# A change to a kernel

A Trainium2 kernel in Tile for eight cores. Each change is traced through the code before it is run; then its result is given, and at the end why.

## The inputs

From the reference program:

~~~python
kernel_name = 'mk_cond_resid_d2_seqx_r4_352840'
~~~

The reference program's inputs, by name, type and shape, before any split over the cores:

~~~text
x: bfloat16 [4, 512, 512]
fside_BxSx1_0: bfloat16 [4, 512, 1]
cond_2048: bfloat16 [4, 512]
L1_cond_ada_w: bfloat16 [512, 3072]
L1_cond_ada_b: bfloat16 [3072]
L1_cond_qkv_w: bfloat16 [512, 6144]
L1_cond_qkv_b: bfloat16 [6144]
L1_cond_out_w: bfloat16 [2048, 512]
L1_cond_out_b: bfloat16 [512]
L1_cond_ffn_w1: bfloat16 [512, 2048]
L1_cond_ffn_b1: bfloat16 [2048]
L1_cond_ffn_w2: bfloat16 [2048, 512]
L1_cond_ffn_b2: bfloat16 [512]
~~~

## The kernel

This version passes the check below.

~~~python
from concourse import mybir
import concourse.bass as bass
from concourse.libnrt import PhysicalAddress, logical_to_physical_core_id, get_dma_mask_from_physical
dt = mybir.dt
F32, BF, I32 = dt.float32, dt.bfloat16, dt.int32
A = mybir.AluOpType
ACT = mybir.ActivationFunctionType
X = mybir.AxisListType.X
POOL, SP, DVE, ACTE, PE = (getattr(mybir.EngineType, n) for n in ("Pool", "SP", "DVE", "Activation", "PE"))
H = 8
SCALE = 128.0 ** -0.5
BIG = -3.0e38
K_TOP = 5120.0
NK = 64
NT = 16
KUP = 45.0
HALF = 30.0
WARM1, WARM2 = 5, 9
GEL = 0.64
EST = 4.744 / 512.0 ** 3
def input_shard_spec():
    b = ("core_a", "core_b")
    return {
        "x": (b, None, None),
        "fside_BxSx1_0": (b, None, None),
        "cond_2048": (b, None),
        "L1_cond_out_w": ("hbm", None),
    }
def _peer(arm, r):
    lg = arm.logical - arm.logical % 8 + r
    ph = logical_to_physical_core_id(lg, arm.node_id_4, trn_type="TRN2")
    pa = PhysicalAddress.from_phys(ph)
    return dict(pid=pa.pnc, routing_id=pa.rid, dma_engine_mask=get_dma_mask_from_physical(arm.pa.phys, ph))
def kernel(tc, ins, outs):
    nc = tc.nc
    out = outs[0]
    ins = {k: t[tuple(slice(None) for _ in t.shape)] for k, t in ins.items()}
    from contextlib import ExitStack
    with ExitStack() as es:
        pool = es.enter_context(tc.sbuf_pool(name="sb", bufs=1))
        wk = es.enter_context(tc.sbuf_pool(name="wk", bufs=3))
        psS = es.enter_context(tc.psum_pool(name="psS", bufs=2))
        psT = es.enter_context(tc.psum_pool(name="psT", bufs=2))
        psO = es.enter_context(tc.psum_pool(name="psO", bufs=2))
        psQ = es.enter_context(tc.psum_pool(name="psQ", bufs=2))
        recv = pool.tile([128, 2, 512], BF, name="recv")
        al = pool.tile([128, 2, 8, 512], BF, name="al")
        xb = pool.tile([128, 4, 512], BF, name="xb")
        vec8 = pool.tile([16, 128], BF, name="vec8")
        vec = pool.tile([64, 128], BF, name="vec")
        rows = pool.tile([128, 4, 512], BF, name="rows")
        tb = pool.tile([128, 512], BF, name="tb")
        wada = pool.tile([128, 4, 3072], BF, name="wada")
        wqkv = pool.tile([128, 4, 3, 1024], BF, name="wqkv")
        wo = pool.tile([128, 8, 512], BF, name="wo")
        w1 = pool.tile([128, 4, 2048], BF, name="w1")
        w2 = pool.tile([128, 16, 512], BF, name="w2")
        x_in = ins["x"][0]
        fs = ins["fside_BxSx1_0"].flatten().rearrange("(j p) -> j p", p=128)
        qw = ins["L1_cond_qkv_w"].rearrange("(k p) (t n) -> p k t n", p=128, t=3)
        qb = ins["L1_cond_qkv_b"].rearrange("(t h p) -> t h p", t=3, p=128)
        ab = ins["L1_cond_ada_b"].rearrange("(r p) -> r p", p=128)
        wa = ins["L1_cond_ada_w"].rearrange("(k p) n -> p k n", p=128)
        for arm in tc.SwitchCoreId([SP], n=128):
            hf = arm.logical % 2
            o0, o1 = hf * 256, (1 - hf) * 256
            nc.sync.dma_start(out=xb[:, 0:2, :], in_=x_in[o0:o0 + 256].rearrange("(j p) m -> p j m", p=128))
            nc.sync.dma_start(out=xb[:, 2:4, :], in_=x_in[o1:o1 + 256].rearrange("(j p) m -> p j m", p=128))
            nc.sync.dma_start(out=vec8[0:2, :], in_=fs[hf * 2:hf * 2 + 2])
            nc.sync.dma_start(out=vec8[2:4, :], in_=fs[2 - hf * 2:4 - hf * 2])
            nc.sync.dma_start(out=vec8[4:8, :], in_=ins["cond_2048"].flatten().rearrange("(j p) -> j p", p=128))
            nc.sync.dma_start(out=vec8[8:16, :], in_=ab[0:8])
            nc.sync.dma_start(out=tb[:], in_=ins["cond_2048"][0].partition_broadcast(128))
            nc.sync.dma_start(out=wada[:, :, 0:1024], in_=wa[:, :, 0:1024])
            for t in (2, 0, 1):
                nc.sync.dma_start(out=wqkv[:, :, t, :], in_=qw[:, :, t, hf * 1024:hf * 1024 + 1024])
            for t in (0, 2):
                nc.sync.dma_start(out=vec[t * 8:t * 8 + 8, :], in_=qb[t, hf * 8:hf * 8 + 8])
            nc.sync.dma_start(out=vec[8:16, :], in_=ab[12:20])
            nc.sync.dma_start(out=vec[24:40, :], in_=ins["L1_cond_ffn_b1"].rearrange("(r p) -> r p", p=128))
            nc.sync.dma_start(out=wada[:, :, 1024:3072], in_=wa[:, :, 1024:3072])
            nc.sync.dma_start(out=rows[:, 0, :], in_=ab[8:12].flatten().partition_broadcast(128))
            nc.sync.dma_start(out=rows[:, 1, :], in_=ab[20:24].flatten().partition_broadcast(128))
            nc.sync.dma_start(out=rows[:, 2, :], in_=ins["L1_cond_out_b"].partition_broadcast(128))
            nc.sync.dma_start(out=rows[:, 3, :], in_=ins["L1_cond_ffn_b2"].partition_broadcast(128))
            nc.sync.dma_start(out=w2[:], in_=ins["L1_cond_ffn_w2"].rearrange("(k p) n -> p k n", p=128))
            nc.sync.dma_start(out=wo[:], in_=ins["L1_cond_out_w"].rearrange("(h p) n -> p h n", p=128))
            nc.sync.dma_start(out=w1[:], in_=ins["L1_cond_ffn_w1"].rearrange("(k p) n -> p k n", p=128))
        onesf = pool.tile([128, 128], F32, name="onesf")
        onesb = pool.tile([128, 128], BF, name="onesb")
        ident = pool.tile([128, 128], BF, name="ident")
        nc.vector.memset(onesb[:], 1.0)
        nc.vector.memset(onesf[:], 1.0)
        nc.gpsimd.affine_select(out=ident[:], in_=onesb[:], pattern=[[-1, 128]], compare_op=A.is_equal, fill=0.0, base=0, channel_multiplier=1)
        iot = pool.tile([128, NK], F32, name="iot")
        ioti = pool.tile([128, NK], I32, name="ioti")
        nc.gpsimd.iota(ioti[:], pattern=[[1, NK]], base=1, channel_multiplier=0)
        nc.gpsimd.tensor_copy(iot[:], ioti[:])
        cst = pool.tile([128, 4], F32, name="cst")
        nc.vector.memset(cst[:, 0:1], 1e-6)
        nc.vector.memset(cst[:, 1:2], -0.5)
        nc.vector.memset(cst[:, 2:3], K_TOP - 131072.0 - 0.5)
        nc.scalar.preload_act_table_set("natural_log_exp_and_others")
        wz = pool.tile([128, 512], BF, name="wz")
        nc.vector.memset(wz[:], 0.0)
        own = pool.tile([128, 2], F32, name="own")
        for arm in tc.SwitchCoreId([POOL], n=128):
            for h in range(2):
                nc.gpsimd.memset(own[:, h:h + 1], BIG if arm.logical % 2 == h else 0.0)
        ms = es.enter_context(ExitStack())
        ms.enter_context(tc.manual_schedule(engines={DVE, ACTE, PE}))
        sm = pool.tile([128, 44], F32, name="sm")
        Z, cn, nmx = sm[:, 0:4], sm[:, 4:8], sm[:, 8:12]
        (thb, tha, nthb, hi, ssum, ssum2, st, st2, hi2, Rk, base, m1, lo1, m2, tau, e1, e2, e3) = (sm[:, i:i + 1] for i in range(12, 30))
        abst = sm[:, 30:32]
        ss = sm[:, 36:39]
        dum = psS.tile([128, 512], F32, name="dum", tag="s")
        def keep_warm(n):
            for _ in range(n):
                nc.tensor.matmul(dum[:], ident[:], wz[:], start=True, stop=True)
        pv = psO.tile([128, 16], BF, name="pv", tag="o")
        sf = pool.tile([128, 16], F32, name="sf")
        v8 = pool.tile([128, 4], BF, name="v8")
        condT = v8[:]
        E = pool.tile([128, 4, 512], F32, name="E", tag="t0")
        adj = pool.tile([128, 4, 512], F32, name="adj", tag="t1")
        kk = pool.tile([128, 2, 4, 512], BF, name="kk", tag="t4")
        mk = pool.tile([128, 2, 4, 512], BF, name="mk", tag="t5")
        z = pool.tile([128, 4, 512], F32, name="z", tag="t6")
        mh = pool.tile([128, 2, 2, 256], BF, name="mh")
        mq = pool.tile([128, 2, 2, 128], BF, name="mq")
        nm0 = pool.tile([128, 4], F32, name="nm0")
        th = pool.tile([128, 1], F32, name="th")
        G = pool.tile([128, NK], F32, name="G")
        def rowmax(g):
            J = slice(2 * g, 2 * g + 2)
            nc.vector.tensor_tensor(mh[:, g], xb[:, J, 0:256], xb[:, J, 256:512], A.max)
            nc.vector.tensor_tensor(mq[:, g], mh[:, g, :, 0:128], mh[:, g, :, 128:256], A.max)
            nc.vector.tensor_reduce(nmx[:, J], mq[:, g], X, A.max, negate=True)
            for j in (2 * g, 2 * g + 1):
                nc.scalar.activation(E[:, j, :], xb[:, j, :], ACT.Exp, bias=nmx[:, j:j + 1], accum_out=Z[:, j:j + 1])
        def adjrow(j):
            nc.vector.scalar_tensor_tensor(adj[:, j, :], E[:, j, :], cn[:, j:j + 1], tb[:], A.mult, A.mult)
        pcol = psO.tile([128, 1], F32, name="pcol", tag="o")
        def count(j):
            nc.vector.tensor_scalar(mk[:, 0, j, :], adj[:, j, :], th[:], None, A.is_ge)
            for c in range(4):
                nc.tensor.matmul(pcol[:], mk[:, 0, j, c * 128:c * 128 + 128], onesb[:, 0:1], start=(j + c == 0), stop=(j + c == 6))
        def mean0(j):
            xc = wk.tile([128, 512], BF, name="xc", tag="p")
            nc.scalar.activation(xc[:], xb[:, j, :], ACT.Copy, scale=-1.0 / 512, accum_out=nm0[:, j:j + 1])
        rowmax(0)
        nc.tensor.transpose(pv[:], vec8[:], ident[0:16, 0:16])
        nc.vector.tensor_copy(sf[:], pv[:])
        nc.vector.tensor_copy(v8[:], sf[:, 4:8])
        nc.vector.tensor_reduce(abst, sf[:, 0:8].rearrange("p (a b) -> p a b", a=2), X, A.add, apply_absolute_value=True)
        pe = psO.tile([128, 2], F32, name="pe", tag="o")
        nc.tensor.matmul(pe[:], onesf[:], abst, start=True, stop=True)
        rowmax(1)
        for arm in tc.SwitchCoreId([POOL], n=128):
            for j in range(4):
                c = ((j + 2 * (arm.logical % 2)) % 4) * 128
                nc.gpsimd.affine_select(out=E[:, j, c:c + 128], in_=E[:, j, c:c + 128], pattern=[[-1, 128]], compare_op=A.not_equal, fill=0.0, base=0, channel_multiplier=1)
        nc.gpsimd.tensor_tensor(E[:, 3, :], E[:, 3, :], tb[:], A.mult)
        nc.vector.reciprocal(cn[:, 0:2], Z[:, 0:2])
        nc.vector.tensor_tensor(cn[:, 0:2], cn[:, 0:2], sf[:, 0:2], A.mult)
        adjrow(0)
        nc.vector.reciprocal(cn[:, 2:4], Z[:, 2:4])
        adjrow(1)
        nc.vector.tensor_tensor(cn[:, 2:4], cn[:, 2:4], sf[:, 2:4], A.mult)
        pes = sm[:, 32:34]
        nc.vector.tensor_copy(pes, pe[:])
        adjrow(2)
        nc.vector.tensor_scalar(th[:], pes[:, 0:1], pes[:, 1:2], EST, A.mult, A.mult)
        mean0(0)
        nc.scalar.activation(adj[:, 3, :], E[:, 3, :], ACT.Copy, scale=cn[:, 3:4])
        nc.gpsimd.tensor_scalar(thb, th[:], GEL / K_TOP, None, A.mult)
        nc.gpsimd.tensor_scalar(tha, th[:], 1.0 - (K_TOP - KUP) * GEL / K_TOP, None, A.mult)
        nc.gpsimd.tensor_scalar(nthb, thb, -1.0, None, A.mult)
        nc.gpsimd.tensor_scalar(st, thb, 2.0 * HALF / NK, None, A.mult)
        nc.gpsimd.tensor_scalar(st2, st, 1.0 / NK, None, A.mult)
        nc.gpsimd.tensor_scalar(G[:], iot[:], st, None, A.mult)
        ada = pool.tile([128, 16], F32, name="ada")
        pas = pool.tile([128, 16], F32, name="pas")
        shb = pool.tile([128, 8], BF, name="shb")
        def cond_cols(i0):
            pa = psS.tile([128, 8], F32, name="pa", tag="s")
            for i in range(8):
                col = (i + i0 * 3 // 2) * 128
                for k in range(4):
                    nc.tensor.matmul(pa[:, i:i + 1], wada[:, k, col:col + 128], condT[:, k:k + 1], start=(k == 0), stop=(k == 3))
            return pa
        pa0 = cond_cols(0)
        nc.scalar.activation(pas[:, 0:8], pa0[:], ACT.Copy)
        nc.gpsimd.tensor_tensor(ada[:, 0:8], pas[:, 0:8], sf[:, 8:16], A.add)
        nc.gpsimd.tensor_scalar(ada[:, 4:8], ada[:, 4:8], 1.0, None, A.add)
        nc.gpsimd.tensor_copy(shb[:, 0:4], ada[:, 0:4])
        count(0)
        count(1)
        count(2)
        count(3)
        for j in range(1, 4):
            mean0(j)
        ccol = pool.tile([128, 1], BF, name="ccol")
        nc.vector.tensor_copy(ccol[:], pcol[:])
        pc = psO.tile([128, 1], F32, name="pc", tag="o")
        nc.tensor.matmul(pc[:], onesb[:], ccol[:], start=True, stop=True)
        nc.vector.tensor_scalar(hi, pc[:], thb, tha, A.mult, A.add)
        pbq = psT.tile([128, 16], F32, name="pbq", tag="t")
        pbs = pool.tile([128, 16], F32, name="pbs")
        def shifted(t, o):
            for h in range(8):
                for k in range(4):
                    nc.tensor.matmul(pbq[:, o + h:o + h + 1], wqkv[:, k, t, h * 128:h * 128 + 128], shb[:, k:k + 1], start=(k == 0), stop=(k == 3))
        shifted(2, 8)
        keep_warm(WARM1)
        for i, J in enumerate((slice(3, 4), slice(2, 3), slice(0, 2))):
            nc.scalar.activation(kk[:, 1, J, :], adj[:, J, :], ACT.Sign, scale=-1.0, bias=hi, accum_out=ss[:, i:i + 1])
        c24 = pool.tile([128, 24], F32, name="c24")
        c8 = pool.tile([128, 8], F32, name="c8")
        nc.vector.scalar_tensor_tensor(z[:, 0:2, :], adj[:, 0:2, :], hi, adj[:, 0:2, :], A.is_lt, A.mult)
        for j in (3, 2):
            nc.gpsimd.tensor_tensor(z[:, j, :], kk[:, 1, j, :], adj[:, j, :], A.mult)
        nc.gpsimd.tensor_scalar(hi2, thb, -(HALF + 0.5), hi, A.mult, A.add)
        nc.vector.max(c24[:, 0:8], z[:, 0:2, :])
        nc.vector.max(c24[:, 8:16], z[:, 3, :])
        nc.vector.max(c24[:, 16:24], z[:, 2, :])
        nc.vector.max(c8[:], c24[:])
        T = pool.tile([128, 2, NK], F32, name="T")
        cmp = pool.tile([128, 2, 8, NK], BF, name="cmp")
        pf = psO.tile([128, 1], F32, name="pf", tag="o")
        for i in range(3):
            nc.tensor.matmul(pf[:], onesf[:], ss[:, i:i + 1], start=(i == 0), stop=(i == 2))
        nc.scalar.activation(Rk, pf[:], ACT.Identity, scale=0.5, bias=cst[:, 2:3])
        nc.scalar.activation(base, Rk, ACT.Identity, scale=nthb, bias=hi2)
        nc.scalar.activation(T[:, 0, :], G[:], ACT.Identity, bias=base)
        nc.gpsimd.tensor_scalar(e1, Rk, 0.0, None, A.is_lt)
        nc.gpsimd.tensor_scalar(e2, hi, 0.0, None, A.is_le)
        nc.gpsimd.tensor_tensor(e2, e1, e2, A.add)
        shifted(0, 0)
        nc.scalar.activation(pbs[:], pbq[:], ACT.Copy)
        for k in range(4):
            nc.scalar.activation(wqkv[:, k, 2, :], wqkv[:, k, 2, :], ACT.Copy, scale=ada[:, 4 + k:5 + k])
        bad8 = pool.tile([128, 1], BF, name="bad8")
        badi = pool.tile([128, 1], I32, name="badi")
        pb8 = psQ.tile([128, 1], F32, name="pb8", tag="q")
        for rd, (mm, nlo, stp, off) in enumerate(((m1, lo1, st, base), (m2, tau, st2, lo1))):
            pk = psO.tile([128, NK], F32, name="pk", tag="o")
            nc.vector.tensor_tensor(cmp[:, rd], T[:, rd, :].unsqueeze(1).to_broadcast([128, 8, NK]), c8[:].unsqueeze(2).to_broadcast([128, 8, NK]), A.is_le)
            for i in range(8):
                nc.tensor.matmul(pk[:], onesb[:], cmp[:, rd, i, :], start=(i == 0), stop=(i == 7))
            for k in (2 * rd, 2 * rd + 1):
                nc.vector.tensor_scalar(wqkv[:, k, 0, :], wqkv[:, k, 0, :], ada[:, 4 + k:5 + k], None, A.mult)
            if rd == 1:
                nc.vector.tensor_scalar(e3, m1, 0.5, e2, A.is_lt, A.add)
                nc.vector.tensor_tensor(bad8[:], c8[:, 7:8], lo1, A.is_ge)
                nc.tensor.matmul(pb8[:], onesb[:], bad8[:], start=True, stop=True)
            jk = wk.tile([128, NK], BF, name="jk", tag="jk")
            nc.vector.tensor_scalar(jk[:], pk[:], Rk, None, A.is_ge, A.add, accum_out=mm)
            nc.vector.tensor_scalar(nlo, mm, stp, off, A.mult, A.add)
            if rd == 0:
                nc.vector.tensor_scalar(T[:, 1, :], iot[:], st2, lo1, A.mult, A.add)
        nc.vector.tensor_scalar(badi[:], pb8[:], e3, 0.5, A.add, A.is_gt)
        for k in range(4):
            nc.gpsimd.tensor_scalar(wqkv[:, k, 1, :], wqkv[:, k, 1, :], ada[:, 4 + k:5 + k], 1.0, A.mult, A.mult)
        keep_warm(WARM2)
        xp = pool.tile([128, 4, 512], F32, name="xp")
        lnw = pool.tile([128, 4, 8], F32, name="lnw")
        def mask(j):
            nc.vector.scalar_tensor_tensor(xp[:, j, :], adj[:, j, :], tau, xb[:, j, :], A.is_ge, A.add, accum_out=lnw[:, j, 0:1])
        mask(0)
        rv = nc.values_load(badi[0:1, 0:1], engines=[DVE], min_val=0, max_val=1)
        xw = pool.tile([128, 4, 32], F32, name="xw")
        wv = pool.tile([128, 8], F32, name="wv")
        with tc.If(rv), tc.tile_critical(name="slow_topk"):
            V, D = nc.vector, nc.vector.drain
            lo_, t_, s_ = (wv[:, i:i + 1] for i in range(3))
            xa, xt, xg, xx = (xw[:, i, :] for i in range(4))
            dneg = z[:, 0, 0:256].rearrange("p (h c) -> p h c", h=2)
            def quads(op):
                D()
                V.transpose(xt, xa)
                D()
                V.tensor_reduce(t_, xt, X, op)
                D()
                for q in range(4):
                    V.tensor_copy(xg[0:32, q:q + 1], wv[32 * q:32 * q + 32, 1:2])
                D()
                V.tensor_reduce(wv[0:32, 1:2], xg[0:32, 0:4], X, op)
                D()
            def spread(n, op, dst):
                V.tensor_copy(xt[0:32, :], wv[0:32, 1:2].to_broadcast([32, 32]))
                D()
                V.transpose(xx[0:32, :], xt[0:32, :])
                D()
                V.tensor_reduce(wv[0:32, 3:4], xx[0:32, 0:n], X, op)
                D()
                for q in range(4):
                    V.tensor_copy(wv[32 * q:32 * q + 32, dst:dst + 1], wv[0:32, 3:4])
                D()
            V.memset(xw[:], 0.0)
            D()
            for h in range(2):
                V.tensor_scalar(dneg[:, h, :], ident[:], own[:, h:h + 1], None, A.mult)
            V.tensor_reduce(xa[:, 0:1], adj[:].rearrange("p a b -> p (a b)"), X, A.max, apply_absolute_value=True)
            quads(A.max)
            spread(32, A.max, 4)
            for h in range(2):
                for j in range(4):
                    c = ((j + 2 * h) % 4) * 128
                    V.tensor_tensor(adj[:, j, c:c + 128], adj[:, j, c:c + 128], dneg[:, h, :], A.add)
                D()
            V.tensor_scalar(lo_, wv[:, 4:5], -1.0, None, A.mult)
            V.tensor_scalar(s_, wv[:, 4:5], 2.001 / NT, None, A.mult)
            D()
            with V.Fori(0, 9):
                V.tensor_scalar(T[:, 0, 0:NT], iot[:, 0:NT], 1.0, s_, A.subtract, A.mult)
                D()
                V.tensor_scalar(T[:, 0, 0:NT], T[:, 0, 0:NT], lo_, None, A.add)
                D()
                for k in range(NT):
                    V.tensor_scalar(mk[:, k % 2], adj[:], T[:, 0, k:k + 1], None, A.is_ge, A.add, accum_out=xa[:, k:k + 1])
                    if k % 2:
                        D()
                quads(A.add)
                V.tensor_scalar(wv[0:32, 1:2], wv[0:32, 1:2], K_TOP, None, A.is_ge)
                D()
                spread(NT, A.add, 5)
                V.tensor_scalar(wv[:, 5:6], wv[:, 5:6], 1.0, s_, A.subtract, A.mult)
                D()
                V.tensor_tensor(lo_, lo_, wv[:, 5:6], A.add)
                V.tensor_scalar(s_, s_, 1.0 / NT, None, A.mult)
                D()
            V.tensor_copy(tau, lo_)
            D()
            mask(0)
        def biases():
            pv2 = psT.tile([128, 40], BF, name="pv2", tag="t")
            nc.tensor.transpose(pv2[:], vec[0:40, :], ident[0:40, 0:40])
            nc.scalar.activation(bias[:], pv2[:], ACT.Copy)
            nc.gpsimd.tensor_tensor(bias[:, 0:8], bias[:, 0:8], pbs[:, 0:8], A.add)
            nc.gpsimd.tensor_tensor(bias[:, 16:24], bias[:, 16:24], pbs[:, 8:16], A.add)
        bias = pool.tile([128, 40], F32, name="bias")
        gate = pool.tile([128, 2, 512], BF, name="gate")
        gb = pool.tile([128, 2, 512], F32, name="gb")
        condB = pool.tile([128, 4, 128], BF, name="condB")
        nc.gpsimd.tensor_copy(condB[:], condT.unsqueeze(2).to_broadcast([128, 4, 128]))
        def gates():
            for g in range(2):
                pg = psQ.tile([128, 512], F32, name="pg", tag="q")
                for k in range(4):
                    nc.tensor.matmul(pg[:], condB[:, k, :], wada[:, k, 1024 + g * 1536:1536 + g * 1536], start=(k == 0), stop=(k == 3))
                nc.vector.tensor_tensor(gate[:, g, :], pg[:], rows[:, g, :], A.add)
                nc.gpsimd.tensor_tensor(gb[:, g, :], rows[:, 2 + g, :], gate[:, g, :], A.mult)
        def fold2(h):
            nc.vector.tensor_tensor(w2[:, h, :], w2[:, h, :], gate[:, 1, :], A.mult)
        x1T = pool.tile([128, 4, 512], BF, name="x1T", tag="t3")
        v = pool.tile([128, 4, 1024], BF, name="v", tag="t4")
        def stats(j):
            L = [lnw[:, j, i:i + 1] for i in range(8)]
            sq = wk.tile([128, 512], BF, name="sq", tag="p")
            nc.scalar.activation(sq[:], xp[:, j, :], ACT.Square, bias=nm0[:, j:j + 1], accum_out=L[1])
            nc.gpsimd.tensor_scalar(L[2], L[0], 1.0 / 512, None, A.mult)
            nc.vector.tensor_scalar(L[3], L[0], 1.0 / 512, nm0[:, j:j + 1], A.mult, A.add)
            nc.vector.scalar_tensor_tensor(L[4], L[3], L[3], cst[:, 0:1], A.mult, A.subtract, reverse1=True)
            nc.scalar.activation(L[5], L[1], ACT.Ln, scale=1.0 / 512, bias=L[4])
            nc.scalar.activation(L[6], L[5], ACT.Exp, scale=-0.5)
        def xhat(j):
            xh = wk.tile([128, 512], BF, name="xh", tag="xh")
            nc.vector.tensor_scalar(xh[:], xp[:, j, :], lnw[:, j, 2:3], lnw[:, j, 6:7], A.subtract, A.mult)
            pt = psT.tile([128, 4, 128], BF, name="pt", tag="t")
            for k in range(4):
                nc.tensor.transpose(pt[:, k, :], xh[:, k * 128:k * 128 + 128], ident[:])
            return pt
        def evac(j, pt):
            nc.vector.tensor_copy(x1T[:, :, j * 128:j * 128 + 128], pt[:])
        def values(j):
            for g in range(2):
                pq = psQ.tile([128, 512], F32, name="pq", tag="q")
                for k in range(4):
                    nc.tensor.matmul(pq[:], x1T[:, k, j * 128:j * 128 + 128], wqkv[:, k, 2, g * 512:g * 512 + 512], start=(k == 0), stop=(k == 3))
                if g and j > 1:
                    nc.vector.tensor_copy(v[:, j, g * 512:g * 512 + 512], pq[:])
                else:
                    nc.scalar.activation(v[:, j, g * 512:g * 512 + 512], pq[:], ACT.Copy)
        stats(0)
        mask(1)
        stats(1)
        p0 = xhat(0)
        mask(2)
        stats(2)
        evac(0, p0)
        p1 = xhat(1)
        mask(3)
        stats(3)
        values(0)
        evac(1, p1)
        p2 = xhat(2)
        values(1)
        evac(2, p2)
        p3 = xhat(3)
        values(2)
        evac(3, p3)
        values(3)
        ms.close()
        biases()
        qT = pool.tile([128, H, 512], BF, name="qT", tag="t6")
        kT = pool.tile([128, H, 512], BF, name="kT", tag="t5")
        aT = pool.tile([128, H, 512], BF, name="aT", tag="t1")
        def qk(h):
            for t, dst in ((0, qT), (1, kT)):
                pq = psQ.tile([128, 512], F32, name="pq", tag="q")
                for k in range(4):
                    nc.tensor.matmul(pq[:], wqkv[:, k, t, h * 128:h * 128 + 128], x1T[:, k, :], start=(k == 0), stop=(k == 3))
                if t == 0:
                    nc.scalar.activation(dst[:, h, :], pq[:], ACT.Identity, bias=bias[:, h:h + 1])
                else:
                    nc.scalar.activation(dst[:, h, :], pq[:], ACT.Copy, scale=SCALE)
        def attn(j, h):
            s = psS.tile([128, 512], F32, name="s", tag="s")
            nc.tensor.matmul(s[:], qT[:, h, j * 128:j * 128 + 128], kT[:, h, :], start=True, stop=True)
            nm = wk.tile([128, 3], F32, name="nm", tag="nm")
            nc.vector.tensor_reduce(nm[:, 0:1], s[:], X, A.max, negate=True)
            p = wk.tile([128, 512], BF, name="p", tag="p")
            nc.scalar.activation(p[:], s[:], ACT.Exp, bias=nm[:, 0:1], accum_out=nm[:, 1:2])
            nc.vector.reciprocal(nm[:, 2:3], nm[:, 1:2])
            pn = wk.tile([128, 512], BF, name="pn", tag="pn")
            nc.gpsimd.tensor_scalar(pn[:], p[:], nm[:, 2:3], 1.0, A.mult, A.mult)
            pt = psT.tile([128, 4, 128], BF, name="ptp", tag="t")
            for c in range(4):
                nc.tensor.transpose(pt[:, c, :], pn[:, c * 128:c * 128 + 128], ident[:])
            pT = wk.tile([128, 4, 128], BF, name="pT", tag="pT")
            nc.vector.tensor_copy(pT[:], pt[:])
            o = psO.tile([128, 128], F32, name="o", tag="o")
            for c in range(4):
                nc.tensor.matmul(o[:], v[:, c, h * 128:h * 128 + 128], pT[:, c, :], start=(c == 0), stop=(c == 3))
            nc.scalar.activation(aT[:, h, j * 128:j * 128 + 128], o[:], ACT.Identity, bias=bias[:, 16 + h:17 + h])
        cc = es.enter_context(tc.collective(replica_groups=[list(range(8))], shared_outs=[recv[:], al[:]], sems=5))
        snd = pool.tile([128, 2, 512], BF, name="snd")
        xs = pool.tile([128, 2, 512], F32, name="xs")
        xr = pool.tile([128, 2, 512], F32, name="xr")
        qk(0)
        pa1 = cond_cols(8)
        nc.scalar.activation(pas[:, 8:16], pa1[:], ACT.Copy)
        nc.gpsimd.tensor_tensor(ada[:, 8:16], pas[:, 8:16], bias[:, 8:16], A.add)
        nc.gpsimd.tensor_scalar(ada[:, 12:16], ada[:, 12:16], 1.0, None, A.add)
        gates()
        for j in range(2):
            nc.gpsimd.tensor_tensor(xs[:, j, :], xp[:, j, :], gb[:, 0, :], A.add)
            nc.gpsimd.tensor_tensor(xr[:, j, :], xp[:, j, :], gb[:, 1, :], A.add)
            nc.gpsimd.tensor_scalar(nm0[:, j:j + 1], lnw[:, j, 2:3], -1.0, None, A.mult)
        for h in range(H):
            if h + 1 < H:
                qk(h + 1)
            for j in (2, 3, 0, 1):
                attn(j, h)
            nc.vector.tensor_tensor(wo[:, h, :], wo[:, h, :], gate[:, 0, :], A.mult)
            if 0 < h < 7:
                fold2(h - 1)
        for j in range(2):
            po = psQ.tile([128, 512], F32, name="po", tag="q")
            for h in range(H):
                nc.tensor.matmul(po[:], aT[:, h, 256 + j * 128:384 + j * 128], wo[:, h, :], start=(h == 0), stop=(h == 7))
            if j:
                nc.vector.tensor_copy(snd[:, j, :], po[:])
            else:
                nc.scalar.activation(snd[:, j, :], po[:], ACT.Copy)
            for arm in tc.SwitchCoreId([POOL], n=128):
                pr = _peer(arm, (arm.logical % 8) ^ 1)
                cc.remote_dma(recv[:, j, :], snd[:, j, :], remote_sem=cc.sems[4 * j], **pr)
        for j in range(2):
            cc.wait_inc(cc.sems[4 * j], 16, acquire=[recv[:, j, :]])
        late = pool.tile([128, 2, 1024], BF, name="late", tag="t5")
        x2T = late[:, 0, :].rearrange("p (k t) -> p k t", k=4)
        y = late[:, 1, :].rearrange("p (j m) -> p j m", j=2)
        x2 = pool.tile([128, 2, 512], F32, name="x2", tag="t3")
        hT = pool.tile([128, 16, 256], BF, name="hT", tag="t0")
        mv = pool.tile([128, 2, 8], F32, name="mv")
        def own_out(j):
            po = psQ.tile([128, 512], F32, name="po2", tag="q")
            for h in range(H):
                nc.tensor.matmul(po[:], aT[:, h, j * 128:j * 128 + 128], wo[:, h, :], start=(h == 0), stop=False)
            nc.tensor.matmul(po[:], ident[:], recv[:, j, :], start=False, stop=True)
            return po
        def post_sum(j, po):
            L = [mv[:, j, i:i + 1] for i in range(8)]
            nc.vector.scalar_tensor_tensor(x2[:, j, :], po[:], 1.0, xs[:, j, :], A.mult, A.add, accum_out=L[0])
            sq = wk.tile([128, 512], BF, name="sq2", tag="p")
            nc.scalar.activation(sq[:], x2[:, j, :], ACT.Square, bias=nm0[:, j:j + 1], accum_out=L[1])
            nc.vector.tensor_scalar(L[2], L[0], 1.0 / 512, None, A.mult)
            nc.vector.tensor_scalar(L[3], L[0], 1.0 / 512, nm0[:, j:j + 1], A.mult, A.add)
            nc.vector.scalar_tensor_tensor(L[4], L[3], L[3], cst[:, 0:1], A.mult, A.subtract, reverse1=True)
        def post_var(j):
            L = [mv[:, j, i:i + 1] for i in range(8)]
            nc.vector.tensor_scalar(L[5], L[1], 1.0 / 512, L[4], A.mult, A.add)
            nc.gpsimd.tensor_tensor(L[6], L[5], cst[:, 1:2], A.pow)
        def post_hat(j):
            L = [mv[:, j, i:i + 1] for i in range(8)]
            xh = wk.tile([128, 512], BF, name="xg", tag="xh")
            nc.vector.tensor_scalar(xh[:], x2[:, j, :], L[2], L[6], A.subtract, A.mult)
            return xh
        def post_t(j, xh):
            pt = psT.tile([128, 4, 128], BF, name="pt2", tag="t")
            for k in range(4):
                nc.tensor.transpose(pt[:, k, :], xh[:, k * 128:k * 128 + 128], ident[:])
            for k in range(4):
                dst = x2T[:, k, j * 128:j * 128 + 128]
                sc, sh = ada[:, 12 + k:13 + k], ada[:, 8 + k:9 + k]
                if k % 2:
                    nc.scalar.activation(dst, pt[:, k, :], ACT.Identity, scale=sc, bias=sh)
                else:
                    nc.vector.tensor_scalar(dst, pt[:, k, :], sc, sh, A.mult, A.add)
        def ffn1(j, g0, g1):
            for f in range(g0 * 4, g1 * 4, 4):
                ph = psS.tile([128, 4, 128], F32, name="ph", tag="s")
                for i in range(4):
                    for k in range(4):
                        nc.tensor.matmul(ph[:, i, :], w1[:, k, (f + i) * 128:(f + i) * 128 + 128], x2T[:, k, j * 128:j * 128 + 128], start=(k == 0), stop=(k == 3))
                for i in range(4):
                    nc.scalar.activation(hT[:, f + i, j * 128:j * 128 + 128], ph[:, i, :], ACT.Gelu, bias=bias[:, 24 + f + i:25 + f + i])
        outr = out[:, :, :].flatten().rearrange("(r j p m) -> p j r m", r=8, j=2, p=128)
        def send(i, j, c0, c1):
            for arm in tc.SwitchCoreId([POOL], n=128):
                r = arm.logical % 8
                base = arm.logical - r
                if r:
                    cc.remote_dma(al[:, j, r, c0:c1], y[:, j, c0:c1], remote_sem=cc.sems[1 + i], **_peer(arm, 0))
        def store(i, j, c0, c1):
            for arm in tc.SwitchCoreId([POOL], n=128):
                r = arm.logical % 8
                base = arm.logical - r
                if r == 0:
                    n = 0
                    me = logical_to_physical_core_id(base, arm.node_id_4, trn_type="TRN2")
                    for q in range(1, 8):
                        ph = logical_to_physical_core_id(base + q, arm.node_id_4, trn_type="TRN2")
                        n += bin(get_dma_mask_from_physical(ph, me)).count("1")
                    cc.wait_inc(cc.sems[1 + i], n, acquire=[al[:, j, :, c0:c1]])
            for arm in tc.SwitchCoreId([SP], n=128):
                if arm.logical % 8 == 0:
                    nc.sync.dma_start(out=outr[:, j, 0, c0:c1], in_=y[:, j, c0:c1])
                    nc.sync.dma_start(out=outr[:, j, 1:8, c0:c1], in_=al[:, j, 1:8, c0:c1])
        def ffn2(j, c0, c1):
            py = psQ.tile([128, c1 - c0], F32, name="py", tag="q")
            for f in range(16):
                nc.tensor.matmul(py[:], hT[:, f, j * 128:j * 128 + 128], w2[:, f, c0:c1], start=(f == 0), stop=(f == 15))
            nc.vector.tensor_tensor(y[:, j, c0:c1], py[:], xs[:, j, c0:c1], A.add)
        ms = es.enter_context(ExitStack())
        ms.enter_context(tc.manual_schedule(engines={DVE, ACTE, PE}))
        nc.scalar.activation(mv[:, 0, 7:8], aT[:, 7, 255:256], ACT.Gelu)
        p0 = own_out(0)
        p1 = own_out(1)
        for h in range(6, 10):
            fold2(h)
        post_sum(0, p0)
        fold2(10)
        post_var(0)
        fold2(11)
        h0 = post_hat(0)
        post_sum(1, p1)
        post_t(0, h0)
        post_var(1)
        ffn1(0, 0, 1)
        h1 = post_hat(1)
        post_t(1, h1)
        for j in range(2):
            nc.gpsimd.tensor_tensor(xs[:, j, :], xr[:, j, :], x2[:, j, :], A.add)
        for h in range(12, 16):
            fold2(h)
        ffn1(0, 1, 4)
        ffn1(1, 0, 4)
        ffn2(0, 0, 512)
        send(0, 0, 0, 512)
        store(0, 0, 0, 512)
        ffn2(1, 0, 256)
        send(1, 1, 0, 256)
        ffn2(1, 256, 512)
        ms.close()
        send(2, 1, 256, 512)
        store(1, 1, 0, 256)
        store(2, 1, 256, 512)
~~~

## The check

Each version is built for the chip and then run in the instruction-level simulator with its race detector on. The run must end, and the outputs must be finite and agree with the reference within bounds. A version can fail by a data race, a semaphore race, a deadlock, NaN or inf, wrong values, a read of memory that it has not written, or a refusal by the build. The simulator fills memory that was never written with NaN and refuses most reads of bytes that still belong to an earlier tile. Tile gives a tile its slot at its first write; tiles of one tag take their slots in the order in which the code first writes them, while other ready work may be reordered; a deadlock over slots is found when the kernel is built.

## Change 1, to the kernel above

~~~diff
--- before.py
+++ after.py
@@ -39,8 +39,8 @@
     with ExitStack() as es:
         pool = es.enter_context(tc.sbuf_pool(name="sb", bufs=1))
         wk = es.enter_context(tc.sbuf_pool(name="wk", bufs=3))
-        psS = es.enter_context(tc.psum_pool(name="psS", bufs=2))
-        psT = es.enter_context(tc.psum_pool(name="psT", bufs=2))
+        psS = es.enter_context(tc.psum_pool(name="psS", bufs=3))
+        psT = es.enter_context(tc.psum_pool(name="psT", bufs=1))
         psO = es.enter_context(tc.psum_pool(name="psO", bufs=2))
         psQ = es.enter_context(tc.psum_pool(name="psQ", bufs=2))
         recv = pool.tile([128, 2, 512], BF, name="recv")
@@ -118,6 +118,7 @@
         def keep_warm(n):
             for _ in range(n):
                 nc.tensor.matmul(dum[:], ident[:], wz[:], start=True, stop=True)
+        tps = psT.tile([128, 2, 4, 128], BF, name="tps", tag="t")
         pv = psO.tile([128, 16], BF, name="pv", tag="o")
         sf = pool.tile([128, 16], F32, name="sf")
         v8 = pool.tile([128, 4], BF, name="v8")
@@ -206,7 +207,7 @@
         pc = psO.tile([128, 1], F32, name="pc", tag="o")
         nc.tensor.matmul(pc[:], onesb[:], ccol[:], start=True, stop=True)
         nc.vector.tensor_scalar(hi, pc[:], thb, tha, A.mult, A.add)
-        pbq = psT.tile([128, 16], F32, name="pbq", tag="t")
+        pbq = psS.tile([128, 16], F32, name="pbq", tag="s")
         pbs = pool.tile([128, 16], F32, name="pbs")
         def shifted(t, o):
             for h in range(8):
@@ -335,7 +336,7 @@
             D()
             mask(0)
         def biases():
-            pv2 = psT.tile([128, 40], BF, name="pv2", tag="t")
+            pv2 = psO.tile([128, 40], BF, name="pv2", tag="o")
             nc.tensor.transpose(pv2[:], vec[0:40, :], ident[0:40, 0:40])
             nc.scalar.activation(bias[:], pv2[:], ACT.Copy)
             nc.gpsimd.tensor_tensor(bias[:, 0:8], bias[:, 0:8], pbs[:, 0:8], A.add)
@@ -368,12 +369,12 @@
         def xhat(j):
             xh = wk.tile([128, 512], BF, name="xh", tag="xh")
             nc.vector.tensor_scalar(xh[:], xp[:, j, :], lnw[:, j, 2:3], lnw[:, j, 6:7], A.subtract, A.mult)
-            pt = psT.tile([128, 4, 128], BF, name="pt", tag="t")
+            pt = tps[:, j % 2]
             for k in range(4):
                 nc.tensor.transpose(pt[:, k, :], xh[:, k * 128:k * 128 + 128], ident[:])
             return pt
         def evac(j, pt):
-            nc.vector.tensor_copy(x1T[:, :, j * 128:j * 128 + 128], pt[:])
+            nc.vector.tensor_copy(x1T[:, :, j * 128:j * 128 + 128], pt)
         def values(j):
             for g in range(2):
                 pq = psQ.tile([128, 512], F32, name="pq", tag="q")
@@ -402,72 +403,146 @@
         values(2)
         evac(3, p3)
         values(3)
-        ms.close()
         biases()
         qT = pool.tile([128, H, 512], BF, name="qT", tag="t6")
         kT = pool.tile([128, H, 512], BF, name="kT", tag="t5")
         aT = pool.tile([128, H, 512], BF, name="aT", tag="t1")
-        def qk(h):
-            for t, dst in ((0, qT), (1, kT)):
-                pq = psQ.tile([128, 512], F32, name="pq", tag="q")
-                for k in range(4):
-                    nc.tensor.matmul(pq[:], wqkv[:, k, t, h * 128:h * 128 + 128], x1T[:, k, :], start=(k == 0), stop=(k == 3))
-                if t == 0:
-                    nc.scalar.activation(dst[:, h, :], pq[:], ACT.Identity, bias=bias[:, h:h + 1])
-                else:
-                    nc.scalar.activation(dst[:, h, :], pq[:], ACT.Copy, scale=SCALE)
-        def attn(j, h):
-            s = psS.tile([128, 512], F32, name="s", tag="s")
-            nc.tensor.matmul(s[:], qT[:, h, j * 128:j * 128 + 128], kT[:, h, :], start=True, stop=True)
-            nm = wk.tile([128, 3], F32, name="nm", tag="nm")
-            nc.vector.tensor_reduce(nm[:, 0:1], s[:], X, A.max, negate=True)
+        pend = {}
+        def qk(h, t, k0, k1):
+            if k0 == 0:
+                pend[t] = psQ.tile([128, 512], F32, name="pq", tag="q")
+            pq = pend[t]
+            for k in range(k0, k1):
+                nc.tensor.matmul(pq[:], wqkv[:, k, t, h * 128:h * 128 + 128], x1T[:, k, :], start=(k == 0), stop=(k == 3))
+        def qk_evac(h, t):
+            if t == 0:
+                nc.scalar.activation(qT[:, h, :], pend[t][:], ACT.Identity, bias=bias[:, h:h + 1])
+            else:
+                nc.scalar.activation(kT[:, h, :], pend[t][:], ACT.Copy, scale=SCALE)
+        ORDER = [(h, j) for h in range(H) for j in (2, 3, 0, 1)]
+        N = len(ORDER)
+        sps, pts, pTs, nms, ps_, pns, os_ = {}, {}, {}, {}, {}, {}, {}
+        def score(i):
+            h, j = ORDER[i]
+            sps[i] = psS.tile([128, 512], F32, name="s", tag="s")
+            nc.tensor.matmul(sps[i][:], qT[:, h, j * 128:j * 128 + 128], kT[:, h, :], start=True, stop=True)
+        def smax(i):
+            nms[i] = wk.tile([128, 3], F32, name="nm", tag="nm")
+            nc.vector.tensor_reduce(nms[i][:, 0:1], sps[i][:], X, A.max, negate=True)
+        def sexp(i):
             p = wk.tile([128, 512], BF, name="p", tag="p")
-            nc.scalar.activation(p[:], s[:], ACT.Exp, bias=nm[:, 0:1], accum_out=nm[:, 1:2])
-            nc.vector.reciprocal(nm[:, 2:3], nm[:, 1:2])
-            pn = wk.tile([128, 512], BF, name="pn", tag="pn")
-            nc.gpsimd.tensor_scalar(pn[:], p[:], nm[:, 2:3], 1.0, A.mult, A.mult)
-            pt = psT.tile([128, 4, 128], BF, name="ptp", tag="t")
+            nc.scalar.activation(p[:], sps[i][:], ACT.Exp, bias=nms[i][:, 0:1], accum_out=nms[i][:, 1:2])
+            pns[i] = wk.tile([128, 512], BF, name="pn", tag="pn")
+            ps_[i] = p
+        def norm(i):
+            nc.vector.reciprocal(nms[i][:, 2:3], nms[i][:, 1:2])
+            nc.gpsimd.tensor_scalar(pns[i][:], ps_[i][:], nms[i][:, 2:3], 1.0, A.mult, A.mult)
+        def trans(i):
+            pts[i] = tps[:, i % 2]
             for c in range(4):
-                nc.tensor.transpose(pt[:, c, :], pn[:, c * 128:c * 128 + 128], ident[:])
-            pT = wk.tile([128, 4, 128], BF, name="pT", tag="pT")
-            nc.vector.tensor_copy(pT[:], pt[:])
-            o = psO.tile([128, 128], F32, name="o", tag="o")
+                nc.tensor.transpose(pts[i][:, c, :], pns[i][:, c * 128:c * 128 + 128], ident[:])
+        def tevac(i):
+            pTs[i] = wk.tile([128, 4, 128], BF, name="pT", tag="pT")
+            nc.vector.tensor_copy(pTs[i][:], pts[i])
+        def av(i):
+            h, j = ORDER[i]
+            os_[i] = psO.tile([128, 128], F32, name="o", tag="o")
             for c in range(4):
-                nc.tensor.matmul(o[:], v[:, c, h * 128:h * 128 + 128], pT[:, c, :], start=(c == 0), stop=(c == 3))
-            nc.scalar.activation(aT[:, h, j * 128:j * 128 + 128], o[:], ACT.Identity, bias=bias[:, 16 + h:17 + h])
+                nc.tensor.matmul(os_[i][:], v[:, c, h * 128:h * 128 + 128], pTs[i][:, c, :], start=(c == 0), stop=(c == 3))
+        def oevac(i):
+            h, j = ORDER[i]
+            nc.scalar.activation(aT[:, h, j * 128:j * 128 + 128], os_[i][:], ACT.Identity, bias=bias[:, 16 + h:17 + h])
         cc = es.enter_context(tc.collective(replica_groups=[list(range(8))], shared_outs=[recv[:], al[:]], sems=5))
         snd = pool.tile([128, 2, 512], BF, name="snd")
         xs = pool.tile([128, 2, 512], F32, name="xs")
         xr = pool.tile([128, 2, 512], F32, name="xr")
-        qk(0)
+        def wide(slot):
+            n = slot - 2
+            if n % 2 or not 0 <= n < 24:
+                return
+            n //= 2
+            c = slice((n % 2) * 256, (n % 2) * 256 + 256)
+            n //= 2
+            g, j = n // 3, n % 3 - 1
+            if j < 0:
+                nc.gpsimd.tensor_tensor(gb[:, g, c], rows[:, 2 + g, c], gate[:, g, c], A.mult)
+            else:
+                nc.gpsimd.tensor_tensor((xr if g else xs)[:, j, c], xp[:, j, c], gb[:, g, c], A.add)
+        outp = {}
+        def out_part(name, tile, h0, h1, last):
+            if h0 == 0:
+                outp[name] = psQ.tile([128, 512], F32, name=name, tag="q")
+            for h in range(h0, h1):
+                nc.tensor.matmul(outp[name][:], aT[:, h, tile * 128:tile * 128 + 128], wo[:, h, :], start=(h == 0), stop=(last and h == 7))
+        def exchange(j):
+            if j:
+                nc.vector.tensor_copy(snd[:, j, :], outp["po%d" % (2 + j)][:])
+            else:
+                nc.scalar.activation(snd[:, j, :], outp["po%d" % (2 + j)][:], ACT.Copy)
+            for arm in tc.SwitchCoreId([POOL], n=128):
+                pr = _peer(arm, (arm.logical % 8) ^ 1)
+                cc.remote_dma(recv[:, j, :], snd[:, j, :], remote_sem=cc.sems[4 * j], **pr)
+        qk(0, 0, 0, 4)
+        qk_evac(0, 0)
+        qk(0, 1, 0, 4)
+        qk_evac(0, 1)
         pa1 = cond_cols(8)
         nc.scalar.activation(pas[:, 8:16], pa1[:], ACT.Copy)
         nc.gpsimd.tensor_tensor(ada[:, 8:16], pas[:, 8:16], bias[:, 8:16], A.add)
         nc.gpsimd.tensor_scalar(ada[:, 12:16], ada[:, 12:16], 1.0, None, A.add)
+        for j in range(2):
+            nc.gpsimd.tensor_scalar(nm0[:, j:j + 1], lnw[:, j, 2:3], -1.0, None, A.mult)
+        score(0)
+        smax(0)
+        sexp(0)
+        qk(1, 0, 0, 4)
+        qk_evac(1, 0)
+        score(1)
+        smax(1)
+        sexp(1)
+        norm(0)
         gates()
-        for j in range(2):
-            nc.gpsimd.tensor_tensor(xs[:, j, :], xp[:, j, :], gb[:, 0, :], A.add)
-            nc.gpsimd.tensor_tensor(xr[:, j, :], xp[:, j, :], gb[:, 1, :], A.add)
-            nc.gpsimd.tensor_scalar(nm0[:, j:j + 1], lnw[:, j, 2:3], -1.0, None, A.mult)
-        for h in range(H):
-            if h + 1 < H:
-                qk(h + 1)
-            for j in (2, 3, 0, 1):
-                attn(j, h)
-            nc.vector.tensor_tensor(wo[:, h, :], wo[:, h, :], gate[:, 0, :], A.mult)
-            if 0 < h < 7:
-                fold2(h - 1)
-        for j in range(2):
-            po = psQ.tile([128, 512], F32, name="po", tag="q")
-            for h in range(H):
-                nc.tensor.matmul(po[:], aT[:, h, 256 + j * 128:384 + j * 128], wo[:, h, :], start=(h == 0), stop=(h == 7))
-            if j:
-                nc.vector.tensor_copy(snd[:, j, :], po[:])
-            else:
-                nc.scalar.activation(snd[:, j, :], po[:], ACT.Copy)
-            for arm in tc.SwitchCoreId([POOL], n=128):
-                pr = _peer(arm, (arm.logical % 8) ^ 1)
-                cc.remote_dma(recv[:, j, :], snd[:, j, :], remote_sem=cc.sems[4 * j], **pr)
+        score(2)
+        smax(2)
+        sexp(2)
+        norm(1)
+        qk(1, 1, 0, 4)
+        qk_evac(1, 1)
+        out_jobs = [("po2", 2, 0, 2), ("po2", 2, 2, 4), ("po2", 2, 4, 7), ("po3", 3, 0, 2), ("po3", 3, 2, 5), ("po2", 2, 7, 8, "po3", 3, 5, 7), ("po3", 3, 7, 8)]
+        for s in range(N + 1):
+            if s + 3 < N:
+                score(s + 3)
+            if s + 2 < N:
+                norm(s + 2)
+            if s + 3 < N:
+                smax(s + 3)
+            if s < N:
+                trans(s)
+                tevac(s)
+            if s >= 1:
+                av(s - 1)
+            if s and s % 2 == 0 and s <= 24:
+                qk_evac((s - 1) // 4 + 2, (s - 1) % 4 // 2)
+            if s >= 1:
+                oevac(s - 1)
+            if s + 3 < N:
+                sexp(s + 3)
+            if s < 24:
+                qk(s // 4 + 2, s % 4 // 2, s % 2 * 2, s % 2 * 2 + 2)
+            elif s >= 25 and s - 25 < len(out_jobs):
+                jb = out_jobs[s - 25]
+                for a in range(0, len(jb), 4):
+                    out_part(jb[a], jb[a + 1], jb[a + 2], jb[a + 3], True)
+                if s == 30:
+                    exchange(0)
+                if s == 31:
+                    exchange(1)
+            h = s // 4
+            if s % 4 == 1 and h < H:
+                nc.vector.tensor_tensor(wo[:, h, :], wo[:, h, :], gate[:, 0, :], A.mult)
+            if s % 4 == 3 and h < 7:
+                fold2(h)
+            wide(s)
         for j in range(2):
             cc.wait_inc(cc.sems[4 * j], 16, acquire=[recv[:, j, :]])
         late = pool.tile([128, 2, 1024], BF, name="late", tag="t5")
@@ -476,12 +551,6 @@
         x2 = pool.tile([128, 2, 512], F32, name="x2", tag="t3")
         hT = pool.tile([128, 16, 256], BF, name="hT", tag="t0")
         mv = pool.tile([128, 2, 8], F32, name="mv")
-        def own_out(j):
-            po = psQ.tile([128, 512], F32, name="po2", tag="q")
-            for h in range(H):
-                nc.tensor.matmul(po[:], aT[:, h, j * 128:j * 128 + 128], wo[:, h, :], start=(h == 0), stop=False)
-            nc.tensor.matmul(po[:], ident[:], recv[:, j, :], start=False, stop=True)
-            return po
         def post_sum(j, po):
             L = [mv[:, j, i:i + 1] for i in range(8)]
             nc.vector.scalar_tensor_tensor(x2[:, j, :], po[:], 1.0, xs[:, j, :], A.mult, A.add, accum_out=L[0])
@@ -500,7 +569,7 @@
             nc.vector.tensor_scalar(xh[:], x2[:, j, :], L[2], L[6], A.subtract, A.mult)
             return xh
         def post_t(j, xh):
-            pt = psT.tile([128, 4, 128], BF, name="pt2", tag="t")
+            pt = tps[:, j % 2]
             for k in range(4):
                 nc.tensor.transpose(pt[:, k, :], xh[:, k * 128:k * 128 + 128], ident[:])
             for k in range(4):
@@ -545,12 +614,13 @@
             for f in range(16):
                 nc.tensor.matmul(py[:], hT[:, f, j * 128:j * 128 + 128], w2[:, f, c0:c1], start=(f == 0), stop=(f == 15))
             nc.vector.tensor_tensor(y[:, j, c0:c1], py[:], xs[:, j, c0:c1], A.add)
-        ms = es.enter_context(ExitStack())
-        ms.enter_context(tc.manual_schedule(engines={DVE, ACTE, PE}))
         nc.scalar.activation(mv[:, 0, 7:8], aT[:, 7, 255:256], ACT.Gelu)
-        p0 = own_out(0)
-        p1 = own_out(1)
-        for h in range(6, 10):
+        for j in range(2):
+            out_part("po%d" % j, j, 0, 8, False)
+        for j in range(2):
+            nc.tensor.matmul(outp["po%d" % j][:], ident[:], recv[:, j, :], start=False, stop=True)
+        p0, p1 = outp["po0"], outp["po1"]
+        for h in range(7, 10):
             fold2(h)
         post_sum(0, p0)
         fold2(10)
~~~

### Trace

1. The diff in order.
 - Pools: psS 2 to 3 banks, psT 2 to 1; psO and psQ stay at 2.
 - New `tps` [128, 2, 4, 128] BF, the only psT tag "t" tile.
 - `pbq` moves to psS tag "s", `pv2` to psO tag "o".
 - `xhat`, `evac` and `post_t` use `tps[:, j % 2]`.
 - The first `ms.close()` and second `ms` opening go, so one manual schedule of DVE, ACT and PE spans attention, exchange and FFN.
 - `qk`/`attn` become staged functions in a software pipeline over 32 (h, j) pairs.
 - `wide` computes `gb`, `xs`, `xr` in halves.
 - `out_part` and `exchange` replace the send projection; `own_out` is split into `out_part` plus an identity matmul.
 - `fold2` indices move.

2. PSUM space. 3+1+2+2 = 8 banks, which the Trainium skill gives as the total. `tps` is 2·4·128·2 = 2048 bytes, exactly one bank. `pbq` is 64 bytes and `pv2` 80, one bank each.

3. Can tag "s" run out while `dum` stays live? First writes are `pa0` (`cond_cols(0)`), `pbq` (`shifted(2, 8)`), then `dum` (`keep_warm(WARM1)`): three slots. `dum` is declared earlier but first written there. No other "s" tile is written until `pa1`, after `pa0` was copied. `score(0)` takes the `pbq` slot, freed by the `pbs` copy, and `score(1)` the `dum` slot after WARM2. Three tiles, three slots.

4. Tag "o": pv, pe, pcol, pc, pf, pk, pk, then pv2. `pv2` needs the first `pk` free, whose `jk` read is earlier on DVE. `os_[0]` takes the second pk's slot. Later, `av(i)` needs `oevac(i-2)`, one step earlier on ACT.

5. Do the halves of `tps` collide in one bank? PE writes one half while DVE may read the other. At step s the lines are `trans(s)`, `tevac(s)`, and at s+1 `trans(s+1)`. They belong to one tile, and Tile orders same-bank accesses by different engines within a tensor, so trans(s+1) waits for tevac(s). A transpose with first_mm clears bits of the whole bank, not data, per the Trainium skill's PSUM page; nothing accumulates there. In the prologue, `evac(0, p0)` precedes `p1 = xhat(1)`, and `evac(1, p1)` precedes xhat(2). `post_t(0)` is finished in code before `post_t(1)`; its ACT and DVE reads share a bank and are ordered alike. The runs are even and aligned, so pair writing by transpose lands properly.

6. psQ and `pend`, by hand. Before the loop: qk(0,0), qk(0,1), qk(1,0), pg0, pg1, qk(1,1), each needing a release two tiles back, whose reader is earlier in code. In the loop, s=0 runs qk(2,0,0,2), s=1 runs qk(2,0,2,4), and s=2 evacuates `((2-1)//4+2, 1%4//2)` = (2,0). At s=2,3 qk(2,1) is built; s=4 evacuates (2,1) and then starts qk(3,0), in the slot freed at s=2. `pend[0]` is overwritten at s=4, after its evacuation. Last: s=23 finishes (7,1) and s=24 gives (23//4+2, 3//2) = (7,1). Heads 2 to 7 are complete.

7. Does any score read a head too early? `score(s+3)` reaches h=1 at s=1, evacuated before the loop. h=2 is i=8 at s=5, after (2,1) at s=4. h=7 is i=28 at s=25, after s=24. Each is ahead by one step.

8. wk slots with 3 buffers under fixed engine order. `smax(s+3)` needs nm[s], last read by Pool in norm(s), at step s-2. `sexp(s+3)` needs p[s], the same reader. `norm(s+2)` writes pn[s+2] and needs pn[s-1], read by trans(s-1) at step s-1. At s=0 norm(2) takes the third pn; at s=1 norm(3) needs trans(0). pT[s] needs av(s-3), at s-2. Every wait points backwards.

9. Order inside a step. PE: score, trans(s), av(s-1), qk. DVE: reciprocal(s+2), smax(s+3), tevac(s). ACT: qk_evac, oevac(s-1), sexp(s+3). The reciprocal waits for sexp(s+2) of step s-1; qk_evac waits for qk of step s-1; trans(s) waits for norm(s) of step s-2. No cycle.

10. Send projection. `out_jobs` has 7 entries, s=25 to 31. po2 heads 4–6 at s=27 need aT i=24, written at s=25, and `wo` 6, scaled at s=25. po2 head 7 at s=30 needs i=28 (s=29) and wo 7 (s=29). po3 heads 5–6 are also ready then; po3 head 7 at s=31 needs i=29, written at s=30. po2 takes the qk(7,0) slot, freed at s=22; po3 at s=28 takes the qk(7,1) slot, freed at s=24. `exchange(0)` and `exchange(1)` follow the closing matmuls. s=32 does av(31) and oevac(31), with no job.

11. Own projection: po0 waits for po2's ACT copy, po1 for po3's DVE copy, both earlier. Heads 0–7 of aT tiles 0 and 1 are written by s=32. `recv` enters after `wait_inc` in code, and both sends precede both waits, so cores do not wait crosswise. The wait counts and semaphores are unchanged.

12. `wide`: slots 2, 4, …, 24 give n = 0..11, hence g 0–1, j -1, 0, 1, two halves each. `gates` still writes `gb` fully, so `wide` rewrites equal values; Tile orders these. xs and xr are fully written before post_sum. All operands are SBUF, legal for Pool. `nm0` is overwritten after its last `stats` read.

13. Folds: `fold2(0..6)` at s=3..27, then 7–9, 10, 11, 12–15: each once. `wo` 0–7 once each, at s=1..29.

14. Reused tags: x2 (t3) follows x1T's last read at s=23; late (t5) follows score(31) at s=28; hT follows E. The remaining `ms.close()` closes the first stack. The collective is now opened inside the manual schedule; printed `send` calls already ran remote DMAs inside one.

15. Nothing found breaks. The riskiest new access is `trans` into a half of `tps` while the other half is being read; the shared tile with `tevac(s)` ahead of `trans(s+1)` closes it. A pass is forecast, with deadlock as the residual risk.

Verdict before the run: it passes the check (chance of passing: 84 in 100).

### Result

The version passed the check.

## Why change 1 passed

A near version read memory that it had not written, or went out of bounds:

~~~text
concourse.bass_interp.WorkerFailure: Worker process crashed during simulation: 1 (exit code 1), 2 (exit code 1), 3 (exit code 1), 4 (exit code 1), 5 (exit code 1), 6 (exit code 1), 7 (exit code 1), 8 (exit code 1)
Worker 1 raised RuntimeError: Attempt to read data for sbuf tensor kT_4381 (id: 75) accessed memory that's potentially conflicting with
- mk_3355 (line 129, id: 32)
(The other workers' errors are in this exception's `raised`, and on stderr.)
~~~

From that version to this one:

~~~diff
--- before.py
+++ after.py
@@ -507,5 +507,6 @@
         sexp(2)
         norm(1)
-        qk(1, 1, 0, 2)
+        qk(1, 1, 0, 4)
+        qk_evac(1, 1)
         out_jobs = [("po2", 2, 0, 2), ("po2", 2, 2, 4), ("po2", 2, 4, 7), ("po3", 3, 0, 2), ("po3", 3, 2, 5), ("po2", 2, 7, 8, "po3", 3, 5, 7), ("po3", 3, 7, 8)]
         for s in range(N + 1):
@@ -521,14 +522,12 @@
             if s >= 1:
                 av(s - 1)
-            pc_ = s + 3
-            done = pc_ - 1
-            if done // 4 + 1 < H and done % 2 == 1 and done > 1:
-                qk_evac(done // 4 + 1, (done % 4) // 2)
+            if s and s % 2 == 0 and s <= 24:
+                qk_evac((s - 1) // 4 + 2, (s - 1) % 4 // 2)
             if s >= 1:
                 oevac(s - 1)
             if s + 3 < N:
                 sexp(s + 3)
-            if pc_ // 4 + 1 < H:
-                qk(pc_ // 4 + 1, (pc_ % 4) // 2, (pc_ % 2) * 2, (pc_ % 2) * 2 + 2)
+            if s < 24:
+                qk(s // 4 + 2, s % 4 // 2, s % 2 * 2, s % 2 * 2 + 2)
             elif s >= 25 and s - 25 < len(out_jobs):
                 jb = out_jobs[s - 25]
~~~

The easiest place to break is the order between `qk_evac(h, 1)`, which writes `kT[:, h, :]`, and `score(s + 3)`, which reads it at the top of each step. The code decides it: the write must be issued before the read.

Head 1 is first scored as i=4 at s=1. Here `qk(1, 1, 0, 4)` and `qk_evac(1, 1)` stand before the loop. For later heads, `qk_evac((s - 1) // 4 + 2, (s - 1) % 4 // 2)` writes head h's `kT` at s=4(h-1), and its first score comes at s=4h-3: s=4 and s=5 for head 2, s=24 and s=25 for head 7. The lead is one step.

The near version issued only `qk(1, 1, 0, 2)` before the loop and the other half at s=0. Its condition on `done` reached `qk_evac(1, 1)` at s=1 (`done` = 3), below `score(4)` in the same step. `score(4)` therefore read `kT[:, 1, :]` unwritten. `kT` and `mk` share tag "t5" and both take 8192 bytes per partition, so those bytes still counted as the mask's, as the message says with `kT_4381` and `mk_3355`. The message does not name the reading instruction, but `score` is the only code that reads `kT`, and `score(4)` is the first one to reach a head not yet written. Head 2 would have been late too, at s=5; not run.

On a chip. No chip run of this version is shown, and a pass in the simulator leaves that open.

The trace in hindsight. The forecast was right. Step 7 decided it, on step 6's slot arithmetic: head 1 is evacuated before the loop and each later head one step before its first score.

Step 4 is false in "`av(i)` needs `oevac(i-2)`, one step earlier on ACT": `av(i)` runs at step i+1 and `oevac(i-2)` at step i-1, two steps earlier. The wait still points backwards.

Step 15 ranked the halves of `tps` as the riskiest access; the near run failed at the pair step 7 closed. The pass settles the residual deadlock doubt for the build and the simulated run. No step rested on left-out lines.

To carry over. When a loop is turned into a software pipeline, compute for the first and last heads the step that writes each slice and the step that first reads it, and where they coincide compare their positions inside the step body.
